# A change to a kernel

A Trainium2 kernel in Tile. Each change is traced through the code before it is run; then its result is given, and at the end why.

## The inputs

The reference program's inputs, by name, type and shape:

~~~text
L0_attn_x: float32 [2, 1024, 256]
L0_attn_Wq: float32 [256, 256]
L0_attn_bq: float32 [256]
L0_attn_Wk: float32 [256, 64]
L0_attn_bk: float32 [64]
L0_attn_Wv: float32 [256, 64]
L0_attn_bv: float32 [64]
L0_attn_Wo: float32 [256, 256]
L0_attn_bo: float32 [256]
L0_ffn_w_gate: int8 [256, 1024]
L0_ffn_w_up: int8 [256, 1024]
L0_ffn_w_down: int8 [1024, 256]
L0_ffn_s_gate: float32 [1024]
L0_ffn_s_up: float32 [1024]
L0_ffn_s_down: float32 [256]
L1_attn_Wq: float32 [256, 2048]
L1_attn_Wk: float32 [256, 2048]
L1_attn_Wv: float32 [256, 2048]
L1_attn_Wa: float32 [256, 16]
L1_attn_ba: float32 [16]
L1_attn_Wb: float32 [256, 16]
L1_attn_bb: float32 [16]
L1_attn_Wg: float32 [256, 2048]
L1_attn_Wo: float32 [2048, 256]
L1_attn_conv_q_w: float32 [2048, 1, 4]
L1_attn_conv_q_b: float32 [2048]
L1_attn_conv_k_w: float32 [2048, 1, 4]
L1_attn_conv_k_b: float32 [2048]
L1_attn_conv_v_w: float32 [2048, 1, 4]
L1_attn_conv_v_b: float32 [2048]
L1_attn_ln_w: float32 [128]
L1_attn_ln_b: float32 [128]
L1_ffn_up_weight: float32 [1024, 256]
L1_ffn_down_weight: float32 [256, 1024]
L1_ffn_up_scale: float32 [1024]
L1_ffn_down_scale: float32 [256]
L1_ffn_output_scale: float32 [1]
~~~

## The kernel

This version passes the check below. Parts that the changes do not touch are left out, as marked.

~~~python
from contextlib import ExitStack
from functools import partial
from itertools import chain
import numpy as np
import concourse.bass as bass
import concourse.tile as tile
from concourse import mybir
from concourse._compat import with_exitstack
F32 = mybir.dt.float32
F32R = mybir.dt.float32r
I8 = mybir.dt.int8
I32 = mybir.dt.int32
AF = mybir.ActivationFunctionType
ALU = mybir.AluOpType
AX = mybir.AxisListType
PSUM = bass.MemoryType.PSUM
P = 128
B, T, E = 2, 1024, 256
NT = B * T // P
TB = T // P
HQ, HKV, D = 32, 8, 8
G = HQ // HKV
ROW = 32
FF = 1024
NF = FF // P
H, DK, KS = 16, 128, 4
SCALE = DK ** -0.5
HP = 2
NS = H // HP
HT = 512
HC = HT // P
Q = 4
BL = P // Q
SB = BL // 2
U = HP * HC
EPS = 1e-5
NEG = -1e30
def constants():
# ... lines 39 to 43 left out
    cosT = np.tile(np.concatenate([cos, cos], 1).T, (P // D, 1))
    sinT = np.tile(np.concatenate([-sin, sin], 1).T, (P // D, 1))
    causal = np.where(j <= i, 0.0, NEG).astype(np.float32)
    idl = np.broadcast_to(np.eye(SB, dtype=np.float32), (P, SB, SB))
    ib = np.tile(np.eye(BL, dtype=np.float32), (Q, 1))
# ... lines 49 to 59 left out
LEAD, SETTLE, EARLY = 1.7, 0.28, 0.27
SPLIT = 0.75
NEXT = 3
DELAY = 7
FSTEP = 3
GBUFS = 3
AHEAD = 4
START = 29
RAW = 4
NORM, NORM_LAST = 'PDAPDAPD', 'DDADADAA'
UNIT, GAP = 120, 10
AT_ROWS, AT_QUERIES, AT_KC, AT_GATE, AT_GATE_ROWS, AT_SCORES = 1, 31, (42, 52), 61, 70.5, (71, 81)
AT_OUT = 9.5
AT_KEYS, AT_DECAY, AT_TRIANGLE = 91, 113, (131, 141, 146)
AT_BLOCKS, BLOCK_STEP = (44, 52, 145), 2.2
AT_LEVELS = 43, 53, 73, 83, 103, 113, 132, 142
AT_FFN = 24
AT_FINISH, AT_FINISH_LAST, AT_HALF = (41, 51, 101, 111), (31, 41, 71, 76), ((22, 30, 46), (12, 18, 36))
FFN0, FFN1, FFN1_LAST, FFN1_TAIL = 7.6, 22.0, 27.0, 40.0
class Places:
    def __init__(self, te):
        self.te, self.streams, self.count, self.held = te, [], 0, 0
    def add(self, gen, at, base=None, share=None, chain=False):
        self.count += 1
        self.streams.append([at, self.count, gen, at if base is None else base, share, chain])
    def run(self, end, idle=()):
        while True:
            due = sorted(p for p in self.streams if p[0] < end)
            if not due:
                return
            p = due[0]
            if p[5] and self.te.count < self.held + 4:
                p = next((o for o in due if o[4]), p)
            before = self.te.count
            w = next(p[2], None)
            if w is None:
                self.streams.remove(p)
            elif p[4]:
                p[0] += w * UNIT / p[4]
            else:
                p[0] = max(p[0], p[3] + w)
            if p[5] and self.te.count > before:
                self.held = self.te.count
class InLine:
    def __init__(self, tc):
        self.tc, self.strict, self.last, self.count = tc, False, None, 0
    def link(self, made):
        if self.strict and self.last is not None:
            self.tc.add_manual_dep(
                made.ins, self.last.ins.name,
                mybir.DependencyInfo(mybir.DependencyClass.NoSync, mybir.DependencyReason.DATA), reason="order",
            )
        self.last = made
        self.count += 1
        return made
def delta_rule(
    tc, a, w1d, xs, ident, load_tokens, store_tokens, mm3, sub_low, rsqrt, layernorm, open_pool, gx, gates, halves,
    before, out, up_scale, down_scale, te, after,
):
    nc = tc.nc
    left, cols, right, outer = ExitStack(), ExitStack(), ExitStack(), ExitStack()
    cst = open_pool(left, "dcst", "left")
    early = open_pool(left, "dearly", "left", 2)
# ... lines 123 to 125 left out
    dram = left.enter_context(tc.tile_pool(name="ddram", bufs=2, space=bass.MemoryType.DRAM))
    ps_p = open_pool(left, "ps_p", "left", 2, PSUM)
    ps_m = open_pool(left, "ps_m", "left", 2, PSUM)
    def open_late():
        pools["late"] = open_pool(right, "dlate", "right", 2)
        pools["w"] = open_pool(outer, "dw", "right")
        for name, bufs in (("c", 2), ("t", 1), ("l", 1)):
            pools[name] = open_pool(right, "ps_" + name, "right", bufs, PSUM)
    def load(src, shape, name, dtype=F32):
        t = cst.tile(shape, dtype, name=name, tag=name)
        nc.sync.dma_start(out=t, in_=src)
        return t
    def half_tile(pool, tag, bufs):
        return pool.tile([P, HT], F32, name=tag, tag=tag, bufs=bufs)
    def bank(pool, tag, name):
        return pool.tile([P, HT], F32, name=name, tag=tag)
    def q4(t):
        return t.rearrange("p (c t) -> p c t", t=P)
    cw = load(a["conv_w"], [P, 3, H, KS], "cw")
    cb = load(a["conv_b"], [P, 3, H], "cb")
# ... lines 146 to 149 left out
    X = cst.tile([3 * BL, 2 * U, 2 * BL], F32, name="X", tag="X")
    nc.gpsimd.memset(X, 0.0)
    lo = cst.tile([P, 2 * U, BL], F32, name="lo", tag="lo")
    dt = cst.tile([P, 2 * U, BL], F32, name="dt", tag="dt")
# ... lines 154 to 156 left out
    halos = cst.tile([P, 3, H, KS - 1], F32, name="halos", tag="halos")
    ends = cst.tile([P, 3, H, KS - 1], F32, name="ends", tag="ends")
    def decay(hi, hd, which, tag):
        t = half_tile(early if tag == "da" else pools["w"], tag, 2)
        nc.sync.dma_start(out=t, in_=halves[hi]["dec"][which, hd].partition_broadcast(P))
        return t
    def weights(m, s):
        w = []
        for part in range(2):
            pool, name = pools["w"] if m == "g" else x2, f"w{m}{part}"
            t = pool.tile([P, 2, HP * P], F32R, name=name, tag=name, bufs=2 if m == "k" else 1)
            nc.sync.dma_start(
                out=t.bitcast(F32),
                in_=w1d[m, part][:, s * HP * P : (s + 1) * HP * P].rearrange("(k p) f -> p k f", p=P),
            )
            w.append(t)
        return w
    st = [dict() for _ in range(B * 2 * NS)]
    state, lines, copied = [None] * NS, Places(te), []
    ended, solved, updated = [], [], []
    last = B * 2 * NS - 1
    def place(i):
        return divmod(i, NS)
    def project(m, i, h):
        hi, s = place(i)
        if h == 0 and ("w" + m) not in st[i]:
            st[i]["w" + m] = weights(m, s)
        wh, wl = st[i]["w" + m]
        xh, xl = halves[hi]["xh"], halves[hi]["xl"]
        pp = bank(ps_p, "p", "pp")
        hs = slice(h * P, (h + 1) * P)
        for k in range(2):
            mm3(pp, wh[:, k, hs], wl[:, k, hs], xh[:, k, :], xl[:, k, :], k == 0, k == 1)
        return pp
    def carry(n):
        nc.gpsimd.memset(ends[:, n], 0.0)
        for d in range(1, KS):
            part = early.tile([P, H, KS - 1], F32, name="part", tag="tmp")
            w = cw[:, n, :, KS - 1 - d : KS - d].to_broadcast([P, H, d])
            nc.gpsimd.tensor_mul(part[:, :, 0:d], halos[:, n, :, KS - 1 - d :], w)
            nc.gpsimd.tensor_add(ends[:, n, :, 0:d], ends[:, n, :, 0:d], part[:, :, 0:d])
    def conv(m, i, h, pp):
        hi, s = place(i)
# ... lines 200 to 216 left out
        hi, s = place(i)
# ... lines 218 to 230 left out
    def keys(i, t0):
        hi, s = place(i)
        col = halves[hi]["col"]
        pps = [project("k", i, h) for h in range(HP)]
        if i < last:
            st[i + 1]["wk"] = weights("k", place(i + 1)[1])
        for h in range(HP):
            taps = conv("k", i, h, pps[h])
        yield t0 + AT_OUT
        for h in range(HP):
            conv_out("k", i, h, pps[h])
        yield t0 + AT_DECAY - AT_KEYS
        lt = early.tile([P, U, P], F32, name="lt", tag="lt", bufs=4)
        st[i]["lt"] = lt
        nc.gpsimd.memset(lt[:, :, 0:1], 0.0)
        for h in range(HP):
            hd = s * HP + h
            dec = decay(hi, hd, 0, "da")
            d1 = early.tile([P, HC, P], F32, name="d1", tag="raw", bufs=RAW)
            nc.gpsimd.affine_select(
                d1, col[:, :, hd].unsqueeze(2).to_broadcast([P, HC, P]),
                pattern=[[0, HC], [1, P]], compare_op=ALU.is_equal, fill=0.0, base=0, channel_multiplier=-1,
            )
            e = half_tile(early, "at", 10)
            after(
                nc.vector.tensor_tensor_scan(e, dec, d1.rearrange("p c t -> p (c t)"), 0.0, ALU.mult, ALU.add), taps
            )
            st[i]["at", h] = e
            em = early.tile([P, HC], F32, name="em", tag="em", bufs=10)
            nc.gpsimd.tensor_scalar(em, q4(e)[:, :, P - 1], -SCALE, None, ALU.mult)
            st[i]["em", h] = em
        for h in range(HP):
            yield t0 + AT_TRIANGLE[h] - AT_KEYS
            e, k = st[i]["at", h], st[i]["k", h]
            pkk = bank(ps_m, "m", "pkk")
            for c in range(HC):
                t = slice(c * P, (c + 1) * P)
                te.link(nc.tensor.matmul(pkk[:, t], lhsT=k[:, t], rhs=k[:, t], start=True, stop=True))
            nc.vector.scalar_tensor_tensor(
                lt[:, h * HC : (h + 1) * HC, 1:P], q4(pkk)[:, :, 1:P], SCALE, q4(e)[:, :, 0 : P - 1],
                ALU.mult, ALU.mult,
            )
        yield t0 + AT_TRIANGLE[2] - AT_KEYS
        n = i % 2
        if n == 0:
            st[i]["d1"] = dram.tile([Q, 2 * U, BL, BL], F32, name="d1_", tag="d1_")
        else:
            st[i]["d1"] = st[i - 1]["d1"]
        for q in range(Q):
            r = slice(q * BL, (q + 1) * BL)
            nc.sync.dma_start(
                out=st[i]["d1"][q, n * U : (n + 1) * U].rearrange("u j t -> j u t"), in_=lt[r, :, r]
            )
    def split_block(i):
        t = early.tile([P, 2 * SB * SB], F32, name="ll", tag="ll", bufs=1)
        b = lambda n: t[:, n * SB * SB : (n + 1) * SB * SB].rearrange("p (j t) -> p j t", t=SB)
        return b(0), b(1), t
    def blocks(i, psum):
        NB = Q * 2 * U
        ll, tt, dd = split_block(i)
# ... lines 291 to 304 left out
        for j in range(SB - 1):
            n, m = j + 1, SB - 1 - j
            tmp = early.tile([P, 64], F32, name="tmp", tag="tmp")
            tm = tmp[:, 0 : n * m].rearrange("p (c r) -> p c r", r=m)
            with tc.high_priority():
                nc.vector.tensor_mul(
                    tm, wide[:, 0:n, j : j + 1].to_broadcast([P, n, m]),
                    ll[:, j : j + 1, j + 1 : SB].to_broadcast([P, n, m]),
                )
                made = nc.vector.tensor_sub(wide[:, 0:n, j + 1 : SB], wide[:, 0:n, j + 1 : SB], tm)
            yield AT_BLOCKS[1] + BLOCK_STEP * (j + 1)
        solved.append(made)
        with tc.high_priority():
            nc.scalar.copy(tt, wide)
        d2_ = dram.tile([2, Q, 2 * U, SB, SB], F32, name="d2_", tag="d2_")
# ... lines 320 to 328 left out
        yield AT_BLOCKS[2]
        with tc.high_priority():
            made = nc.vector.transpose(dd, dt.rearrange("p u t -> p (u t)"))
            if te.strict and updated:
                after(made, updated[-1])
        st[i]["dd"] = dd.rearrange("p (u t) -> p u t", t=BL)
    def levels(i, psum):
        dd = st[i]["dd"]
        quarter = [slice(q * BL, (q + 1) * BL) for q in range(Q)]
        p0 = bank(*psum, "p0").rearrange("p (u t) -> p u t", t=BL)
        with tc.high_priority():
            for v in range(2 * U):
                for r in quarter:
                    te.link(nc.tensor.matmul(p0[r, v, :], lhsT=lo[r, v, :], rhs=dd[r, v, :], start=True, stop=True))
        n0 = early.tile([P, 2 * U, BL], F32, name="n0", tag="tt", bufs=1)
# ... lines 344 to 364 left out
        A, Z = slice(0, 64), slice(64, 128)
# ... lines 366 to 371 left out
        n1 = early.tile([P, 2 * U, BL], F32, name="n1", tag="tt", bufs=1)
# ... lines 373 to 386 left out
        for n in range(2):
# ... lines 388 to 392 left out
            n3 = early.tile([P, U, 64], F32, name="n3", tag="n3", bufs=1)
# ... lines 394 to 400 left out
    def pair(m, i):
        pps = [project(m, i, h) for h in range(HP)]
        for h in range(HP):
            conv(m, i, h, pps[h])
        if i < last:
            yield AT_OUT
        for h in range(HP):
            conv_out(m, i, h, pps[h])
    def key_rows(i, h):
        k, em = st[i]["k", h], st[i]["em", h]
        pk = bank(ps_m, "m", "pk")
        for c in range(HC):
            t = slice(c * P, (c + 1) * P)
            te.link(nc.tensor.transpose(pk[:, t], k[:, t], ident))
        kc = conv_pool.tile([P, HC, P], F32, name="kc", tag="kc", bufs=4)
        for c in range(HC):
            nc.scalar.activation(kc[:, c, :], q4(pk)[:, c, :], AF.Copy, scale=em[:, c : c + 1])
        st[i]["kc", h] = kc
    def scores(i, h):
        e, k, q = st[i]["at", h], st[i]["k", h], st[i]["q", h]
        pkq = bank(ps_m, "m", "pkq")
        for c in range(HC):
            t = slice(c * P, (c + 1) * P)
            te.link(nc.tensor.matmul(pkq[:, t], lhsT=k[:, t], rhs=q[:, t], start=True, stop=True))
        nc.vector.scalar_tensor_tensor(e, pkq, -SCALE, e, ALU.mult, ALU.mult)
    def decays(i):
        hi, s = place(i)
        st[i]["dg"] = [decay(hi, s * HP + h, 1, "dg") for h in range(HP)]
    def decayed(i, h):
        q, k, gs = st[i]["q", h], st[i]["k", h], st[i]["dg"][h]
        nc.gpsimd.tensor_mul(q4(k)[:, :, 1:P], q4(k)[:, :, 1:P], q4(gs)[:, :, 0 : P - 1])
        nc.gpsimd.tensor_mul(q, q, gs)
    def gate(i):
        st[i]["pg"] = [project("g", i, h) for h in range(HP)]
    def gate_rows(i):
        for h in range(HP):
            g = half_tile(pools["late"], "gt", 5)
            made = nc.scalar.activation(g, st[i]["pg"][h], AF.Tanh, scale=0.5)
            if copied:
                after(made, copied[-1])
            st[i]["gt", h] = g
    def others(i):
        if i != 1:
            for _ in pair("v", i):
                yield AT_ROWS + AT_OUT
            yield AT_QUERIES
            for _ in pair("q", i):
                yield AT_QUERIES + AT_OUT
        for h in range(HP):
            yield AT_KC[h]
            key_rows(i, h)
        if i > 0:
            yield AT_GATE
            decays(i)
            gate(i)
            if i < last:
                yield AT_GATE_ROWS
            gate_rows(i)
        for h in range(HP):
            yield AT_SCORES[h]
            scores(i, h)
            if i > 0:
                decayed(i, h)
    def rest_of_first():
        decays(0)
        for h in range(HP):
            decayed(0, h)
        te.strict, te.last = True, ended[0]
        for m in "vq":
            drain(pair(m, 1))
    def gate_of_first():
        gate(0)
        yield GAP
        gate_rows(0)
    def finish(i, o, m, chunks, places):
        hi, s = place(i)
# ... lines 477 to 479 left out
        if chunks[0] == 0:
            st[i]["wo"] = []
            for part in range(2):
                t = pools["late"].tile([P, HP, E], F32R, name=f"wo{part}", tag=f"wo{part}", bufs=1)
# ... lines 484 to 491 left out
        rs, nb = m[:, :, 2], m[:, :, 3]
        rsqrt(rs, m[:, :, 1], m[:, :, 4], m[:, :, 5], EPS * SCALE * SCALE, nc.gpsimd if i < last else None)
        nc.vector.scalar_tensor_tensor(nb, m[:, :, 0], -1.0, rs, ALU.mult, ALU.mult)
        for c in chunks:
# ... lines 496 to 505 left out
        for h in range(HP):
# ... lines 507 to 514 left out
            yh = pools["late"].tile([P, HT], F32R, name="yh", tag="yh", bufs=2)[:, 0 : nc_ * P]
            yl = pools["late"].tile([P, HT], F32R, name="yl", tag="yl", bufs=2)[:, 0 : nc_ * P]
# ... lines 517 to 534 left out
    def recur(i):
        hi, s = place(i)
        ge = halves[hi]["ge"]
        M = state[s] if hi % 2 else None
        lt = st[i]["lt"]
        o = pools["late"].tile([P, HC, HP, P], F32, name="o", tag="o")
        m = pools["late"].tile([P, HC * HP, 6], F32, name="om", tag="om")
        def moments(c):
            for h in range(HP):
                st6 = pools["late"].tile([P, 6], F32, name="ost", tag="ost")
# ... lines 545 to 554 left out
        for c in range(HC):
# ... lines 556 to 564 left out
            prs = pools["late"].tile([P, HP * P], F32, name="prs", tag="prs")
# ... lines 566 to 575 left out
            wc = pools["late"].tile([P, HP * P], F32, name="wc", tag="wc")
# ... lines 577 to 580 left out
            if hi % 2 == 0 or c < HC - 1:
                pm = bank(pools["c"], "c", "pm")
                keep = dict(tag="S", bufs=NS) if c == HC - 1 else dict(tag="M")
                Mn = pools["late"].tile([P, HP * P], F32, name="M", **keep)
# ... lines 585 to 606 left out
            M = Mn
# ... lines 608 to 610 left out
    def raws(dtype=F32):
        return early.tile([P, KS - 1 + HT], dtype, name="raw", tag="raw", bufs=RAW)[:, 0:HT]
    def last_ffn():
        def ring(tag, shape, dtype=F32R, pool=early):
            bufs = {"k": 10, "at": 10, "lt": 4}.get(tag, 2)
            return pool.tile(shape, dtype, name="s" + tag, tag=tag, bufs=bufs)
# ... lines 617 to 637 left out
        for j, (hi, c0, nc_) in enumerate(pieces):
# ... lines 639 to 691 left out
            for n in range(0, nc_, 2):
# ... lines 693 to 698 left out
                nc.vector.tensor_add(xc, pt, xc)
                layernorm(gx, x, c0 + n, 2, "lf")
                store_tokens(out, hi * HC + c0 + n, xc)
                yield 0.5
    def drain(g):
        for _ in g:
            pass
    for i in range(-AHEAD, last + 1):
        te.strict = i >= 0
        t = i * UNIT
        if i == -2:
            drain(blocks(0, (ps_m, "m")))
            drain(before)
            ended.append(te.last)
        if i == -1:
            drain(keys(3, 0))
            drain(levels(0, (ps_m, "m")))
            open_late()
        if i < -1:
            lines.add(keys(i + AHEAD, 0), t)
        elif i >= 0 and i + AHEAD <= last:
            lines.add(keys(i + AHEAD, AT_KEYS), t + AT_KEYS, t)
        if i == -2:
            lines.add(others(0), t)
        elif i == -1:
            rest_of_first()
        elif 0 <= i < last:
            lines.add(others(i + 1), t + AT_ROWS, t)
        if i == 0:
            lines.add(gate_of_first(), t + AT_ROWS)
        if i >= 0:
            lines.add(recur(i), t, chain=True)
            if i % 2 == 0 and i + 2 <= last:
                lines.add(blocks(i + 2, (pools["l"], "l")), t + AT_BLOCKS[0], t)
            if i % 2 == 1 and i + 1 <= last:
                lines.add(levels(i + 1, (pools["l"], "l")), t + AT_LEVELS[0], t)
        hi, s = place(i + AHEAD + 1)
        if s == 0 and 0 < hi < 2 * B:
            lines.add(gates(hi, raws, (ps_m, "m")), t, share=3.1)
        if i == -AHEAD:
            lines.add(before, t, share=FFN0)
        if i == START:
            ffn1 = last_ffn()
            next(ffn1)
        if i == START + 1:
            lines.add(ffn1, t + AT_FFN, share=FFN1)
        for p in lines.streams:
            if i == last and p[4] == FFN1:
                p[4] = FFN1_LAST
        lines.run(t + UNIT)
    for p in lines.streams:
        if p[4]:
            p[4] = FFN1_TAIL
    lines.run(np.inf)
    for g in (outer, right, cols, left):
        g.close()
@with_exitstack
def tile_two_layers(ctx: ExitStack, tc: tile.TileContext, a, out):
    nc = tc.nc
    te = InLine(tc)
    const = ctx.enter_context(tc.tile_pool(name="const", bufs=1))
    drams = ctx.enter_context(tc.tile_pool(name="drams", bufs=1, space=bass.MemoryType.DRAM))
    xs = drams.tile([B * T, E], F32, name="xs", tag="xs")
    def load(pool, src, shape, dtype=F32, name=None, eng=None):
        t = pool.tile(shape, dtype, name=name, tag=name)
        (eng or nc.sync).dma_start(out=t, in_=src)
        return t
    def load_row(pool, src, n, name):
        t = pool.tile([P, n], F32, name=name, tag=name)
        nc.scalar.dma_start(out=t, in_=src.partition_broadcast(P))
        return t
    def sub_low(eng, lo, full, hi):
        eng.tensor_sub(lo, full, hi)
    ident = const.tile([P, P], F32, name="ident", tag="ident")
    def load_tokens(pool, n, count, bufs=1, tag="xtok"):
        t = pool.tile([P, count, E], F32, name="xtok", tag=tag, bufs=bufs)
        nc.sync.dma_start(out=t, in_=xs[n * P : (n + count) * P, :].rearrange("(n p) e -> p n e", p=P))
        return t
    def store_tokens(dst, n, t):
        nc.sync.dma_start(out=dst[n * P : (n + t.shape[1]) * P, :].rearrange("(n p) e -> p n e", p=P), in_=t)
    def rsqrt(y, var, v, t, eps=EPS, eng=None):
        nc.vector.tensor_scalar(v, var, eps, None, ALU.add)
        nc.vector.tensor_scalar(t.bitcast(I32), v.bitcast(I32), 1, None, ALU.logical_shift_right)
        nc.vector.tensor_scalar(y.bitcast(I32), t.bitcast(I32), -1, 0x5F3759DF, ALU.mult, ALU.add)
        for _ in range(3):
            if eng is None:
                nc.vector.tensor_mul(t, y, y)
                nc.vector.scalar_tensor_tensor(t, t, -0.5, v, ALU.mult, ALU.mult)
                nc.vector.scalar_tensor_tensor(y, t, 1.5, y, ALU.add, ALU.mult)
            else:
                eng.tensor_mul(t, y, y)
                eng.tensor_mul(t, t, v)
                eng.tensor_scalar(t, t, -0.5, 1.5, ALU.mult, ALU.add)
                eng.tensor_mul(y, y, t)
    def layernorm(pool, x, t0, n, tag="ln"):
        m = pool.tile([P, n, 11], F32, name=tag, tag=tag)
        for i in range(n):
            nc.vector.bn_stats(m[:, i, 5:11], x[:, t0 + i, :])
            nc.vector.bn_aggr(m[:, i, 0:2], m[:, i, 5:11])
        rsqrt(m[:, :, 2], m[:, :, 1], m[:, :, 3], m[:, :, 4])
        for i in range(n):
            nc.vector.tensor_scalar(
                x[:, t0 + i, :], x[:, t0 + i, :], m[:, i, 0:1], m[:, i, 2:3], ALU.subtract, ALU.mult
            )
    def transpose_split(psum, tag, x, hi, lo, n, col):
        pt = psum.tile([P, 2, 2 * P], F32, name="pt", tag=tag)
        for k in range(2):
            for i in range(2):
                te.link(nc.tensor.transpose(pt[:, k, i * P : (i + 1) * P], x[:, n + i, k * P : (k + 1) * P], ident))
        nc.scalar.copy(hi[:, :, col : col + 2 * P], pt)
        sub_low(nc.vector, lo[:, :, col : col + 2 * P], pt, hi[:, :, col : col + 2 * P])
    def mm3(out, lhi, llo, rhi, rlo, k0=True, k1=True):
        te.link(nc.tensor.matmul(out, lhsT=lhi, rhs=rhi, start=k0, stop=False))
        te.link(nc.tensor.matmul(out, lhsT=lhi, rhs=rlo, start=False, stop=False))
        te.link(nc.tensor.matmul(out, lhsT=llo, rhs=rhi, start=False, stop=k1))
    def after(later, earlier):
        tc.add_manual_dep(
            later.ins, earlier.ins.name,
            mybir.DependencyInfo(mybir.DependencyClass.NoSync, mybir.DependencyReason.DATA), reason="order",
        )
    anchor = {}
    w1d = {}
    def split_weights(pool):
        for m in "kqvgo":
            for part in range(2):
                shape = [H * P, E] if m == "o" else [E, H * P]
                w1d[m, part] = drams.tile(shape, F32, name=f"w1{m}{part}", tag=f"w1{m}{part}")
        pieces = [(m, c, k) for c in range(0, H * P, 256) for m in "kqvgo" for k in range(2)]
        loaded = []
        def view(t, m, c, k):
            return t[c + k * P : c + (k + 1) * P, :] if m == "o" else t[k * P : (k + 1) * P, c : c + 256]
        split = []
        for n in range(len(pieces) + 2):
            if n < len(pieces):
                f = pool.tile([P, 256], F32, name="wf", tag="wf", bufs=2)
                after(nc.sync.dma_start(out=f, in_=view(a["w1" + pieces[n][0]], *pieces[n])), anchor["mm"])
                loaded.append(f)
            if 0 < n <= len(pieces):
                f = loaded[n - 1]
                hi = pool.tile([P, 256], F32R, name="wfh", tag="wfh", bufs=2)
                lo = pool.tile([P, 256], F32R, name="wfl", tag="wfl", bufs=2)
# ... lines 840 to 848 left out
    def open_pool(group, name, side, bufs=1, space=bass.MemoryType.SB):
        return group.enter_context(tc.tile_pool(name=name, bufs=bufs, side=side, space=space))
    halves = [dict() for _ in range(2 * B)]
    def gates(hi, raw, psum):
        hv = halves[hi]
        xh = hv["xh"] = gx.tile([P, 2, HT], F32R, name="x2h", tag="x2h")
        xl = hv["xl"] = gx.tile([P, 2, HT], F32R, name="x2l", tag="x2l")
        col = hv["col"] = gx.tile([P, HC, H], F32, name="col", tag="col")
        ge = hv["ge"] = gx.tile([P, H, HC], F32, name="ge", tag="ge")
        dec = hv["dec"] = drams.tile([2, H, HT], F32, name=f"dec{hi}", tag=f"dec{hi}")
        bank = lambda name: psum[0].tile([P, HT], F32, name=name, tag=psum[1])
        for i in range(0, HC, 2):
            xp = raw().rearrange("p (n e) -> p n e", e=E)
            n = hi * HC + i
            nc.sync.dma_start(out=xp, in_=xs[n * P : (n + 2) * P, :].rearrange("(n p) e -> p n e", p=P))
            transpose_split(*psum, xp, xh, xl, 0, i * P)
            yield 0.5
        wabs = a["wab"].rearrange("(k p) f -> p k f", p=P)
        wab = [raw(t)[:, 0 : 4 * H].rearrange("p (k f) -> p k f", k=2) for t in (F32, F32R, F32R)]
        nc.sync.dma_start(out=wab[0], in_=wabs)
        nc.gpsimd.dma_start(out=wab[1], in_=wabs)
        sub_low(nc.vector, wab[2], wab[0], wab[1])
        pab = bank("pab")[0 : 2 * H]
        for k in range(2):
            mm3(pab, wab[1][:, k, :], wab[2][:, k, :], xh[:, k, :], xl[:, k, :], k == 0, k == 1)
        ab = raw()[0 : 2 * H]
        nc.scalar.activation(ab, pab, AF.Sigmoid, bias=bab)
        yield 1.3
        pc = bank("pc")[:, 0 : HC * 2 * H].rearrange("p (c h) -> p c h", c=HC)
        for n in range(HC):
            te.link(nc.tensor.transpose(pc[:, n, :], ab[:, n * P : (n + 1) * P], ident[0 : 2 * H, 0 : 2 * H]))
        nc.vector.tensor_scalar(col, pc[:, :, H : 2 * H], SCALE, None, ALU.mult)
        gam = raw()[0 : 2 * H]
        for n in range(HC):
            t = slice(n * P, (n + 1) * P)
            nc.vector.tensor_tensor_scan(
                gam[0:H, t], ab[0:H, t], zero[0:H].to_broadcast([H, P]), 1.0, ALU.mult, ALU.add
            )
        nc.gpsimd.memset(ab[0:H].rearrange("h (c t) -> h c t", t=P)[:, :, 0:1], 0.0)
        nc.sync.dma_start(out=dec[0], in_=ab[0:H])
        nc.sync.dma_start(out=dec[1], in_=gam[0:H])
        dg = raw()[0:H, 0 : H * HC].rearrange("h (g c) -> h g c", c=HC)
        nc.vector.tensor_mul(
            dg, ident[0:H, 0:H].unsqueeze(2).to_broadcast([H, H, HC]),
            gam[0:H].rearrange("h (c t) -> h c t", t=P)[:, :, P - 1].unsqueeze(1).to_broadcast([H, H, HC]),
        )
        pe = bank("pe")[:, 0 : H * HC]
        te.link(nc.tensor.matmul(pe, lhsT=ones, rhs=dg.rearrange("h g c -> h (g c)"), start=True, stop=True))
        nc.vector.tensor_copy(ge, pe.rearrange("p (h c) -> p h c", c=HC))
        yield 0.8
    l0, keep, first = ExitStack(), ExitStack(), ExitStack()
    gx = open_pool(ctx, "gx", "right", 2)
    small = gx.tile([P, 2 * NF], F32, name="small", tag="small", bufs=1)
    bab, zero, down_scale, up_scale = small[0 : 2 * H, 0:1], small[:, 1:2], small[:, 2:4], small[:, NF:]
    nc.vector.memset(zero, 0.0)
    def load_small():
        for d in (
            nc.sync.dma_start(out=bab, in_=a["bab"]),
            nc.sync.dma_start(out=small[:, 4:5], in_=a["out_s"].partition_broadcast(P)),
            nc.sync.dma_start(out=down_scale, in_=a["dn_s"]),
            nc.sync.dma_start(out=up_scale, in_=a["up_s"]),
        ):
            after(d, anchor["mm"])
        nc.gpsimd.tensor_mul(down_scale, down_scale, small[:, 4:5].to_broadcast([P, 2]))
    ones = gx.tile([H, P], F32, name="ones", tag="ones", bufs=1)
    nc.vector.memset(ones, 1.0)
    toks = open_pool(l0, "toks", "right")
    x = toks.tile([P, NT, E], F32, name="x", tag="x")
# ... lines 917 to 919 left out
    dram = keep.enter_context(tc.tile_pool(name="adram", bufs=1, space=bass.MemoryType.DRAM))
# ... lines 921 to 925 left out
    NW = 704
    wsrc = a["wqkv"].rearrange("(k p) f -> p k f", p=P)
    xsrc = a["xT"].rearrange("(k p) t -> p k t", p=P)
    def load_x(b, half):
        cols = slice(b * T + half * 512, b * T + half * 512 + 512)
        xf = work.tile([P, 2, 512], F32, name="xf", tag="xf", bufs=1)
        xh = gx.tile([P, 2, HT], F32R, name="x2h", tag="x2h")
        xl = gx.tile([P, 2, HT], F32R, name="x2l", tag="x2l")
# ... lines 934 to 939 left out
        def split():
            for k in range(2):
                if b == 0:
                    d = nc.scalar.copy(xh[:, k, :], xf[:, k, :])
                    if half:
                        after(d, anchor["t"])
                sub_low(nc.vector, xl[:, k, :], xf[:, k, :], xh[:, k, :])
            return xh, xl
        return split
    whi = wat.tile([P, 2, NW], F32R, name="whi", tag="whi")
    wlo = wat.tile([P, 2, NW], F32R, name="wlo", tag="wlo")
    rope = wat.tile([P, 2, T], F32, name="rope", tag="rope")
    def load_w(c, eng):
        wf = work2.tile([P, 2, c.stop - c.start], F32, name="wf", tag="es", bufs=4)
        eng.dma_start(out=wf, in_=wsrc[:, :, c])
        def split():
            nc.scalar.copy(whi[:, :, c], wf)
            sub_low(nc.vector, wlo[:, :, c], wf, whi[:, :, c])
        return split
    def load_rope(half):
        c = slice(half * 512, half * 512 + 512)
        nc.sync.dma_start(out=rope[:, :, c], in_=a["c_rope"][:, :, c])
# ... lines 962 to 973 left out
    masks = wat.tile([P, 2, P], F32R, name="masks", tag="masks")
    nc.gpsimd.dma_start(out=masks, in_=a["c_mask"])
    ident_4, mask_k = masks[:, 0, :].unsqueeze(1).to_broadcast([P, G, P]), masks[:, 1, :]
    NKT = 3
    kTs = [big.tile([P, G, T], F32R, name=f"kT{i}", tag=f"kT{i}") for i in range(NKT)]
    zo = wat.tile([P, P], F32, name="zo", tag="zo")
    nc.vector.memset(zo, 0.0)
    qds = [[dram.tile([4, G, ROW, T], F32, name=f"qd{b}{i}", tag=f"qd{b}{i}") for i in range(2)] for b in range(B)]
    ads = [[dram.tile([4, G, ROW, T], F32, name=f"ad{b}{i}", tag=f"ad{b}{i}") for i in range(2)] for b in range(B)]
    kds = [dram.tile([HKV, 3 * D, T], F32, name=f"kd{b}", tag=f"kd{b}") for b in range(B)]
    def clear_rows(b, m, kvs=slice(0, 4)):
        n = (kvs.stop - kvs.start) * G * (ROW - 3 * D)
        d = nc.scalar.dma_start(
            out=qds[b][m][kvs, :, 3 * D :, :].rearrange("k g r (n t) -> (k g) r n t", t=P),
            in_=zo[0:n].unsqueeze(1).to_broadcast([n, TB, P]),
        )
        if "mm" in anchor:
            after(d, anchor["mm"])
    clear_rows(0, 0, slice(0, 1))
    def clear_keys(t):
        for g in range(G):
            nc.gpsimd.tensor_copy(t[:, g, :], pat[:, g : g + 1].to_broadcast([P, T]))
    clear_keys(kTs[0])
    vaugs = [big.tile([P, TB, HKV, ROW], F32, name=f"vaug{i}", tag=f"vaug{i}") for i in range(B)]
# ... lines 998 to 1000 left out
    NMX = 3
    mxs = [wat.tile([P, TB, TB // 2, G], F32, name=f"mx{i}", tag=f"mx{i}") for i in range(NMX)]
# ... lines 1003 to 1006 left out
    def project(b, m, half, xs):
        xh, xl = xs
        c0, nr = (192, 448, 0)[m], (P, P, 64)[m]
        c = slice(half * 512, half * 512 + 512)
        tt = []
        pp = ps_s.tile([P, 2, 512], F32, name="pp", tag="s")
        for r in range(2):
            w0 = c0 + r * nr
            for k in range(2):
                n = P if r else nr
                mm3(pp[0:n, r, :], whi[:, k, w0 : w0 + n], wlo[:, k, w0 : w0 + n],
                    xh[:, k, :], xl[:, k, :], k == 0, k == 1)
            t = work.tile([P, 512], F32, name="t", tag="t", bufs=4)
            anchor["t"] = nc.vector.scalar_tensor_tensor(
                t[0:nr], pp[0:nr, r, :], bqk[0:nr, 2 * m + r : 2 * m + r + 1], rope[0:nr, r, c], ALU.add, ALU.mult
            )
            tt.append(t)
        if m == 2:
            if half == 0:
                pool, tag, bufs = (work2, "es", 4) if b == 0 else (work, "xf", 1)
                vts[b] = pool.tile([P, 2, 512], F32, name="vt", tag=tag, bufs=bufs)
            nc.scalar.activation(vts[b][:, half, :], pp[:, 1, :], AF.Identity, bias=bqk[:, 5:6])
        t = tt[0]
        eng = nc.vector if b == 0 and m != 1 else nc.gpsimd
        eng.tensor_add(t[0:nr], t[0:nr], tt[1][0:nr])
        hi = work.tile([P, 512], F32R, name="hi", tag="hi")
        lo = work.tile([P, 512], F32R, name="lo", tag="lo")
        nc.scalar.copy(hi[0:nr], t[0:nr])
        sub_low(eng, lo[0:nr], t[0:nr], hi[0:nr])
        hf, lf = hi.bitcast(F32), lo.bitcast(F32)
        if m < 2:
            for s, src in enumerate((hf, hf, lf)):
                nc.sync.dma_start(
                    out=qds[b][m][:, :, s * D : s * D + D, c].rearrange("k g r t -> (k g) r t"), in_=src
                )
        else:
            for s, src in enumerate((hf, lf, hf)):
                nc.sync.dma_start(out=kds[b][:, s * D : s * D + D, c], in_=src[0:64, :])
    def values(b, half):
        pv = ps_e.tile([P, 4, P], F32, name="pv", tag="e")
        for i in range(4):
            te.link(nc.tensor.transpose(pv[:, i, :], vts[b][:, half, i * P : (i + 1) * P], ident))
        nc.vector.tensor_copy(
            vaugs[b][:, half * 4 : half * 4 + 4, :, 0:D], pv[:, :, 64:P].rearrange("p i (h d) -> p i h d", d=D)
        )
    def maxima(b, kv):
        kT = kTs[(b * HKV + kv) % NKT]
        qd = qds[b][kv // 4][kv % 4].rearrange("g r t -> (g r) t")
        qT = big.tile([P, T], F32R, name="qT", tag="qT", bufs=3)
# ... lines 1056 to 1064 left out
        for it in range(TB):
            q_ = qT[:, it * P : (it + 1) * P]
            for j0 in range(0, it + 1, 2):
                n = min(2, it + 1 - j0)
                ps = ps_s.tile([P, 2, 512], F32, name="ps", tag="s")
# ... lines 1070 to 1089 left out
    def settle(kT, qT, mx, t0=0, nt=TB):
        c = slice(t0 * P, (t0 + nt) * P)
        nm = work.tile([P, TB, G], F32, name="nm", tag="nm")[:, 0:nt, :]
# ... lines 1093 to 1095 left out
        mp = work.tile([P, 2 * G * TB], F32, name="mp", tag="mp")[:, 0 : 2 * G * nt]
# ... lines 1097 to 1100 left out
        pt = ps_e.tile([64, P], F32, name="pt", tag="e")[0 : 2 * G * nt]
        te.link(nc.tensor.transpose(pt, mp, ident))
        mr = work.tile([64, P], F32R, name="mr", tag="mr", bufs=1)[0 : 2 * G * nt]
# ... lines 1104 to 1109 left out
    def settle_next():
        b, kv = min(settling)
        kT, qT, mx = settling.pop((b, kv))
        if (b, kv) == (0, 0):
            settle(kT, qT, mx, TB // 2, TB // 2)
        else:
            settle(kT, qT, mx)
        ready[b, kv] = qT, kT
    def attend(b, kv, done):
        qT, kT = ready.pop((b, kv))
        for ih in range(2):
            av = ps_av.tile([P, 512], F32, name="av", tag="av")
            njb = 4 * ih + 4
            for jb in range(njb):
                i0 = max(jb * P, ih * 512)
                w = (ih + 1) * 512 - i0
                es = work2.tile([P, G, 512], F32, name="es", tag="es", bufs=4)
                exps = []
                n = 512 // w
                for g0 in range(0, G, n):
                    ps = ps_e.tile([P, 512], F32, name="ps", tag="e")
# ... lines 1131 to 1149 left out
    def weigh(b, kv, ih, jb, av, es, i0, w, n, done, exps=None):
# ... lines 1151 to 1158 left out
        if jb == njb - 1:
            avs = work2.tile([P, 512], F32, name="avs", tag="avs", bufs=1)
# ... lines 1161 to 1165 left out
    def heads_out(b, m, ih, last):
        c = slice(ih * 512, (ih + 1) * 512)
        ad = ads[b][m][:, :, :, c]
        if ih == 0:
            yTs[b, m] = work2.tile([P, T], F32, name="yT", tag="yT")
        yT = yTs[b, m][:, c]
        rd = work2.tile([P, 512], F32, name="rd", tag="rd", bufs=1)
# ... lines 1173 to 1176 left out
        else:
            den = work2.tile([64, P], F32, name="den", tag="den", bufs=1)
# ... lines 1179 to 1183 left out
    def residual(b):
        if b == 0:
            wout["w"] = wout_pool.tile([P, 2, E], F32, name="wo0", tag="wo0")
            wout["b"] = wout_pool.tile([P, E], F32, name="bo", tag="bo")
# ... lines 1188 to 1196 left out
    def layer_out(b, ih):
        for n in range(4 * ih, 4 * ih + 4):
            po = ps_e.tile([P, E], F32, name="po", tag="e")
            for k in range(2):
                te.link(nc.tensor.matmul(
                    po, lhsT=yTs[b, k][:, n * P : (n + 1) * P], rhs=wout["w"][:, k, :], start=(k == 0), stop=(k == 1)
                ))
            nc.vector.tensor_add(x[:, b * TB + n, :], po, x[:, b * TB + n, :])
        layernorm(gx, x, b * TB + 4 * ih, 4)
# ... lines 1206 to 1246 left out
                def done(ih, b=b, kv=kv):
                    if kv % 4 == 3:
                        heads_out(b, kv // 4, ih, b == B - 1 and kv == HKV - 1 and ih == 1)
                    if kv == HKV - 1:
                        late.append([DELAY, b, ih])
# ... lines 1252 to 1261 left out
    def open_ffn(group):
        wfp = open_pool(group, "wffn", "right")
        tiles = []
        for name, shape in (("w_gate", [P, 2, FF]), ("w_up", [P, 2, FF]), ("w_down", [P, NF, E])):
            t = wfp.tile(shape, F32R, name=name, tag=name)
# ... lines 1267 to 1270 left out
        half, both = [wfp.tile([P, NF], F32, name=name, tag=name) for name in ("half", "both")]
        nc.vector.tensor_scalar(half, s_gate, 0.5, None, ALU.mult)
        nc.vector.tensor_mul(both, half, s_up)
        s_down = load_row(wfp, a["s_down"], E, "s_down")
# ... lines 1275 to 1277 left out
        def new(tag, shape, bufs, dtype=F32):
            return pool.tile(shape, dtype, name=tag, tag=tag, bufs=bufs)
        def block(n):
# ... lines 1281 to 1285 left out
            po = [ps_o.tile([P, E], F32, name="po", tag="o") for _ in range(2)]
            for f in range(NF + 2):
                if f < NF:
                    ph = ps_h.tile([P, 2, 2 * P], F32, name="ph", tag="h")
                    fs = slice(f * P, (f + 1) * P)
                    for r, w in enumerate((w_gate, w_up)):
                        for k in range(2):
                            for i in range(2):
                                te.link(nc.tensor.matmul(
                                    ph[:, r, :], lhsT=w[:, k, fs], rhs=xp[i][:, k, :],
                                    start=(k == 0 and i == 0), stop=(k == 1 and i == 1),
                                ))
                    h, hh, hl = (
                        new("fh", [P, 2 * P], 2), new("fhh", [P, 2 * P], 4, F32R), new("fhl", [P, 2 * P], 4, F32R)
                    )
                    gt, one = new("fg", [P, 2 * P], 2), slice(f, f + 1)
                    if n < TB:
                        nc.scalar.activation(gt, ph[:, 0, :], AF.Tanh, scale=half[:, one])
                        nc.vector.scalar_tensor_tensor(gt, gt, 1.0, ph[:, 0, :], ALU.add, ALU.mult)
                        nc.vector.scalar_tensor_tensor(h, ph[:, 1, :], both[:, one], gt, ALU.mult, ALU.mult)
                        nc.vector.tensor_copy(hh, h)
# ... lines 1307 to 1313 left out
                if f >= 2:
                    g = f - 2
                    for i in range(2):
                        for r, h in enumerate(hs[g]):
                            te.link(nc.tensor.matmul(
                                po[i], lhsT=h[:, i * P : (i + 1) * P], rhs=w_down[:, g, :],
                                start=(g == 0 and r == 0), stop=(g == NF - 1 and r == 1),
                            ))
                    yield 0.43
            for i in range(2):
                y = new("fy", [P, E], 2)
                nc.vector.tensor_mul(y, po[i], s_down)
                nc.vector.tensor_add(x[:, n + i, :], y, x[:, n + i, :])
            layernorm(pool, x, n, 2)
            store_tokens(xs, n, x[:, n : n + 2, :])
            yield 0.2
        def run(blocks):
            for n in blocks:
                yield from block(n)
        gpool = open_pool(gate_group, "graw", "right", GBUFS)
        def gate0():
            return gates(0, lambda t=F32: gpool.tile([P, HT], t, name="graw", tag="graw"), (ps_h, "h"))
        return run, gate0
    one_, two_, wts_ = first_pass(), second_pass(), split_weights(work)
    ffn0, ffn_group, gate_group = None, ExitStack(), ExitStack()
    p1 = p2 = 0.0
    steps = -SPLIT * 4
    while two_ is not None:
        if settling and min(settling)[0] * HKV + min(settling)[1] < p2 + SETTLE:
            settle_next()
        if one_ is not None and p1 < p2 + (LEAD if p2 >= EARLY else EARLY):
            w = next(one_, None)
            steps += SPLIT
            while steps >= 1:
                next(wts_, None)
                steps -= 1
            if w is None:
# ... lines 1351 to 1360 left out
        else:
            w = next(two_, None)
            if w is None:
                two_ = None
            else:
                p2 += w
            if ffn0:
                for _ in range(FSTEP):
                    next(part0, None)
    for _ in part0:
        pass
    gate_group.close()
    keep.close()
    def rest():
        yield from ffn0(range(TB, NT, 2))
        ffn_group.close()
        l0.close()
    delta_rule(
        tc, a, w1d, xs, ident, load_tokens, store_tokens, mm3, sub_low, rsqrt, layernorm, open_pool, gx, gates, halves,
        rest(), out, up_scale, down_scale, te, after,
    )
def kernel(**inp):
    import concourse.bacc as bacc
    from concourse.bass_utils import run_bass_kernel_spmd
    def cols(v):
        return v.reshape(-1, P).T
    def words(v):
        return np.ascontiguousarray(v).view(np.int32)
    def turned(w):
        s = w.shape
        w = w.reshape(s[:-1] + (-1, 2, D // 2))
        return np.concatenate([w[..., 1:2, :], w[..., 0:1, :]], axis=-2).reshape(s)
    l0 = lambda n: np.asarray(inp["L0_" + n])
    l1 = lambda n: np.asarray(inp["L1_" + n])
    x = l0("attn_x").reshape(B * T, E)
    wq, wk = l0("attn_Wq"), l0("attn_Wk")
    bq, bk = l0("attn_bq"), l0("attn_bk")
    pad = lambda v: np.concatenate([v, v])
    arrays = {
        "x": x,
        "xT": x.T,
        "wqkv": np.concatenate([wk, turned(wk), l0("attn_Wv"), wq[:, :P], turned(wq)[:, :P], wq[:, P:], turned(wq)[:, P:]], axis=1),
        "bqk": np.stack([bq[:P], turned(bq)[:P], bq[P:], turned(bq)[P:], pad(bk), np.concatenate([turned(bk), l0("attn_bv")])], axis=1),
        "wo0": l0("attn_Wo"),
        "bo": l0("attn_bo"),
        "w_gate": words(l0("ffn_w_gate")),
        "w_up": words(l0("ffn_w_up")),
        "w_down": words(l0("ffn_w_down")),
        "s_gate": cols(l0("ffn_s_gate")),
        "s_up": cols(l0("ffn_s_up")),
        "s_down": l0("ffn_s_down"),
        "w1q": l1("attn_Wq"),
        "w1k": l1("attn_Wk"),
        "w1v": l1("attn_Wv"),
        "w1g": l1("attn_Wg"),
        "w1o": l1("attn_Wo"),
        "wab": np.concatenate([l1("attn_Wa"), l1("attn_Wb")], axis=1),
        "bab": np.concatenate([l1("attn_ba"), l1("attn_bb")]).reshape(2 * H, 1),
        "conv_w": np.stack([l1(f"attn_conv_{m}_w").reshape(H, P, KS) for m in "qkv"]).transpose(2, 0, 1, 3),
        "conv_b": np.stack([l1(f"attn_conv_{m}_b").reshape(H, P) for m in "qkv"]).transpose(2, 0, 1),
        "ln_w": l1("attn_ln_w").reshape(P, 1),
        "ln_b": l1("attn_ln_b").reshape(P, 1),
        "up": l1("ffn_up_weight").T,
        "dn": l1("ffn_down_weight").T,
        "up_s": cols(l1("ffn_up_scale")),
        "dn_s": cols(l1("ffn_down_scale")),
        "out_s": l1("ffn_output_scale"),
    }
    arrays.update(constants())
    nc = bacc.Bacc("TRN2", target_bir_lowering=False, num_devices=1)
    feed, aps = {}, {}
    for name, v in arrays.items():
        v = np.ascontiguousarray(v)
        feed["in_" + name] = v
        aps[name] = nc.dram_tensor("in_" + name, v.shape, mybir.dt.from_np(v.dtype), kind="ExternalInput").ap()
    out = nc.dram_tensor("out_0", (B * T, E), F32, kind="ExternalOutput").ap()
    with tile.TileContext(nc, schedule_with_timeline_sim=True) as tc:
        tile_two_layers(tc, aps, out)
    r = run_bass_kernel_spmd(nc, [feed], core_ids=[0])
    return r.results[0]["out_0"].reshape(B, T, E)
~~~

## The check

Each version is built for the chip and then run in the instruction-level simulator with its race detector on. The run must end, and the outputs must be finite and agree with the reference within bounds. A version can fail by a data race, a semaphore race, a deadlock, NaN or inf, wrong values, a read of memory that it has not written, or a refusal by the build. The simulator fills memory that was never written with NaN and refuses most reads of bytes that still belong to an earlier tile. Tile gives a tile its slot at its first write; tiles of one tag take their slots in the order in which the code first writes them, while other ready work may be reordered; a deadlock over slots is found when the kernel is built. The race detector takes semaphore waits and drains, with what follows from them, as order. Queue order serves between TensorE's matmuls and transposes, except in the row-tile case below; on another engine it does not order a compute instruction's write after an earlier compute instruction's read, whatever the distance. It also counts as data races, when nothing orders them, two engines on one PSUM bank and 32-partition quadrant, reads included; two matmuls from different row tiles of one tiling mode into one bank and quadrant; and two Pool instructions in which different Q7 cores both read or both write the same 16 partitions, the cores being counted from each operand's start partition. A wait on an engine's compute instruction covers its earlier compute instructions. Most reads of SBUF or PSUM bytes last written under another tensor's name are refused, padding included.

## Change 1, to the kernel above

~~~diff
--- before.py
+++ after.py
@@ -1,4 +1,4 @@
-from contextlib import ExitStack
+from contextlib import ExitStack, nullcontext
 from functools import partial
 from itertools import chain
 import numpy as np
@@ -114,7 +114,7 @@
         return made
 def delta_rule(
     tc, a, w1d, xs, ident, load_tokens, store_tokens, mm3, sub_low, rsqrt, layernorm, open_pool, gx, gates, halves,
-    before, out, up_scale, down_scale, te, after,
+    before, out, up_scale, down_scale, te, after, anchor,
 ):
     nc = tc.nc
     left, cols, right, outer = ExitStack(), ExitStack(), ExitStack(), ExitStack()
@@ -307,10 +307,12 @@
             tmp = early.tile([P, 64], F32, name="tmp", tag="tmp")
             tm = tmp[:, 0 : n * m].rearrange("p (c r) -> p c r", r=m)
             with tc.high_priority():
-                nc.vector.tensor_mul(
+                made = nc.vector.tensor_mul(
                     tm, wide[:, 0:n, j : j + 1].to_broadcast([P, n, m]),
                     ll[:, j : j + 1, j + 1 : SB].to_broadcast([P, n, m]),
                 )
+                if j == 0 and te.strict:
+                    after(made, anchor["norm"])
                 made = nc.vector.tensor_sub(wide[:, 0:n, j + 1 : SB], wide[:, 0:n, j + 1 : SB], tm)
             yield AT_BLOCKS[1] + BLOCK_STEP * (j + 1)
         solved.append(made)
@@ -426,10 +428,12 @@
     def decays(i):
         hi, s = place(i)
         st[i]["dg"] = [decay(hi, s * HP + h, 1, "dg") for h in range(HP)]
-    def decayed(i, h):
+    def decayed(i, h, which="kq"):
         q, k, gs = st[i]["q", h], st[i]["k", h], st[i]["dg"][h]
-        nc.gpsimd.tensor_mul(q4(k)[:, :, 1:P], q4(k)[:, :, 1:P], q4(gs)[:, :, 0 : P - 1])
-        nc.gpsimd.tensor_mul(q, q, gs)
+        if "k" in which:
+            nc.gpsimd.tensor_mul(q4(k)[:, :, 1:P], q4(k)[:, :, 1:P], q4(gs)[:, :, 0 : P - 1])
+        if "q" in which:
+            nc.gpsimd.tensor_mul(q, q, gs)
     def gate(i):
         st[i]["pg"] = [project("g", i, h) for h in range(HP)]
     def gate_rows(i):
@@ -463,11 +467,15 @@
                 decayed(i, h)
     def rest_of_first():
         decays(0)
-        for h in range(HP):
-            decayed(0, h)
+        for which in "kq":
+            for h in range(HP):
+                decayed(0, h, which)
         te.strict, te.last = True, ended[0]
         for m in "vq":
             drain(pair(m, 1))
+        ks = keys(AHEAD, AT_KEYS)
+        next(ks)
+        lines.add(ks, next(ks), 0)
     def gate_of_first():
         gate(0)
         yield GAP
@@ -716,16 +724,17 @@
             open_late()
         if i < -1:
             lines.add(keys(i + AHEAD, 0), t)
-        elif i >= 0 and i + AHEAD <= last:
+        elif i > 0 and i + AHEAD <= last:
             lines.add(keys(i + AHEAD, AT_KEYS), t + AT_KEYS, t)
         if i == -2:
             lines.add(others(0), t)
         elif i == -1:
+            drain(gates(1, raws, (ps_m, "m")))
             rest_of_first()
         elif 0 <= i < last:
             lines.add(others(i + 1), t + AT_ROWS, t)
         if i == 0:
-            lines.add(gate_of_first(), t + AT_ROWS)
+            lines.add(gate_of_first(), t + AT_QUERIES)
         if i >= 0:
             lines.add(recur(i), t, chain=True)
             if i % 2 == 0 and i + 2 <= last:
@@ -733,7 +742,7 @@
             if i % 2 == 1 and i + 1 <= last:
                 lines.add(levels(i + 1, (pools["l"], "l")), t + AT_LEVELS[0], t)
         hi, s = place(i + AHEAD + 1)
-        if s == 0 and 0 < hi < 2 * B:
+        if s == 0 and 1 < hi < 2 * B:
             lines.add(gates(hi, raws, (ps_m, "m")), t, share=3.1)
         if i == -AHEAD:
             lines.add(before, t, share=FFN0)
@@ -790,16 +799,17 @@
                 eng.tensor_mul(t, t, v)
                 eng.tensor_scalar(t, t, -0.5, 1.5, ALU.mult, ALU.add)
                 eng.tensor_mul(y, y, t)
-    def layernorm(pool, x, t0, n, tag="ln"):
+    def layernorm(pool, x, t0, n, tag="ln", eng=None):
         m = pool.tile([P, n, 11], F32, name=tag, tag=tag)
         for i in range(n):
             nc.vector.bn_stats(m[:, i, 5:11], x[:, t0 + i, :])
             nc.vector.bn_aggr(m[:, i, 0:2], m[:, i, 5:11])
-        rsqrt(m[:, :, 2], m[:, :, 1], m[:, :, 3], m[:, :, 4])
+        rsqrt(m[:, :, 2], m[:, :, 1], m[:, :, 3], m[:, :, 4], eng=eng)
         for i in range(n):
-            nc.vector.tensor_scalar(
+            made = nc.vector.tensor_scalar(
                 x[:, t0 + i, :], x[:, t0 + i, :], m[:, i, 0:1], m[:, i, 2:3], ALU.subtract, ALU.mult
             )
+        return made
     def transpose_split(psum, tag, x, hi, lo, n, col):
         pt = psum.tile([P, 2, 2 * P], F32, name="pt", tag=tag)
         for k in range(2):
@@ -1320,12 +1330,13 @@
                                 start=(g == 0 and r == 0), stop=(g == NF - 1 and r == 1),
                             ))
                     yield 0.43
-            for i in range(2):
-                y = new("fy", [P, E], 2)
-                nc.vector.tensor_mul(y, po[i], s_down)
-                nc.vector.tensor_add(x[:, n + i, :], y, x[:, n + i, :])
-            layernorm(pool, x, n, 2)
-            store_tokens(xs, n, x[:, n : n + 2, :])
+            with tc.high_priority() if n == NT - 2 else nullcontext():
+                for i in range(2):
+                    y = new("fy", [P, E], 2)
+                    nc.vector.tensor_mul(y, po[i], s_down)
+                    nc.vector.tensor_add(x[:, n + i, :], y, x[:, n + i, :])
+                anchor["norm"] = layernorm(pool, x, n, 2, eng=nc.gpsimd)
+                store_tokens(xs, n, x[:, n : n + 2, :])
             yield 0.2
         def run(blocks):
             for n in blocks:
@@ -1377,7 +1388,7 @@
         l0.close()
     delta_rule(
         tc, a, w1d, xs, ident, load_tokens, store_tokens, mm3, sub_low, rsqrt, layernorm, open_pool, gx, gates, halves,
-        rest(), out, up_scale, down_scale, te, after,
+        rest(), out, up_scale, down_scale, te, after, anchor,
     )
 def kernel(**inp):
     import concourse.bacc as bacc
~~~

### Trace

1. Hunks in order.
- `nullcontext` is imported, and `delta_rule` gains `anchor`.
- `blocks`: the first multiply (`j == 0`, strict) gets a NoSync edge from `anchor["norm"]`.
- `decayed` gains `which`; `rest_of_first` scales both k tiles, then both q tiles.
- `rest_of_first` also starts `keys(4, 91)`: tags `p`, `wk`, `k`, `far`, PSUM pool `ps_p`.
- `keys(i + AHEAD, AT_KEYS)` is now added for `i > 0` only.
- `gates(1, ...)` is drained at i = -1 (tags `raw`, `m`, `x2h`, `x2l`, `col`, `ge`), and the later share-driven start now needs `1 < hi`.
- `gate_of_first` moves from 1 to 31.
- `layernorm` takes `eng` and returns its last instruction. The FFN block passes `nc.gpsimd`, stores `anchor["norm"]`, and runs its last tail at high priority.

2. Can `anchor["norm"]` be missing or point forward? `blocks(0)` is drained at i = -2, where `te.strict = i >= 0` is False, so the `and` skips the lookup. `drain(before)` follows and runs blocks n = 8, 10, 12, 14, each setting the key. The next call is `blocks(2)` at i = 0, with strict True, and the value is from n = 14. Both ends are `nc.vector` instructions (`tensor_scalar`, then `tensor_mul`), so the edge runs from an older instruction to a newer one on one engine. No cycle arises, and data waits are still Tile's.

3. Is `rsqrt` on GpSimd legal in the FFN? The operands are columns of `m = pool.tile([P, n, 11], F32, ...)`, taken from a `pool` whose opening is left out. `bn_stats` writes columns 5:11 and `bn_aggr` columns 0:2. `rsqrt` writes v in column 3, t in 4 and y in 2 on VectorE. The `eng` branch then does three rounds of `t=y*y; t=t*v; t=-0.5t+1.5; y=y*t`, the same Newton formula. The Trainium skill says GpSimd cannot access PSUM; the other tiles of this pool, such as `fy`, are fed to ordinary SBUF work, and `x` is an SBUF tile in `toks`. Each Pool operand starts at partition 0 with 128 partitions, so each core reads what it wrote itself. Crossings between VectorE and Pool go through the tile `m`, which Tile tracks.

4. Does the high-priority tail break slot order? `n == NT - 2` is 14, the last of range(8, 16, 2). The block holds no yield, so the context closes before another stream runs. Tags `fy` and the layernorm tag `ln` are still first written in code order, whatever the priority. The reads of `po[i]` depend on the final `stop=True` matmuls. No forward dependency appears.

5. `gates(1)` at i = -1: are its inputs ready? It reads xs tiles n = 4 and 6, rows 512 to 1023, stored by the FFN over the first TB tiles; all FFN generators are drained by i = -2. `xs` is one DRAM tile, so the load is ordered after the stores. `bab`, `zero`, `ones` and `ident` were written before `gates(0)` used them. `raws` is defined above the loop and `early` is open.

6. Do the `gx` rings hold two halves? Tags `x2h`, `x2l`, `col` and `ge` have bufs = 2. `gates(0)` holds one slot and `gates(1)` takes the other, which for `x2h` and `x2l` was previously used by the last `load_x`. `gates(2)` starts at i = 11 (place(16)) and takes half 0's slot; the last k projection of half 0 is keys(7), in unit 3, and v, q and g of unit 7 are coded by unit 7. That order is as before.

7. `raw` has 4 slots. In `gates(1)`: xp, xp, three wab, then ab, gam, dg. When ab needs a fourth slot the xp tiles are finished. gam is slot-shared with a wab tile whose reader, the `mm3` group behind pab, precedes ab. `m` has 2 banks: pt, pt, pab, pc, pe pass through in turn, each evacuated. Every release depends on earlier-coded work.

8. TensorE order: strict is False during `gates(1)`, then `te.strict, te.last = True, ended[0]`. The v(1), q(1) and k(4) projections chain from `ended[0]`. Could a chained matmul wait on something later? Their `p` banks are freed by the previous pair's `conv` and `conv_out`, coded earlier. `conv` bodies are left out. Groups in `p` are whole 512-column banks with `start` on the first matmul, so no shared zero region arises.

9. `keys(4, 91)` by hand: i = 4 gives hi 0, s 4. `st[4]["wk"]` comes from `keys(3, 0)`, drained earlier at i = -1. It loads `st[5]["wk"]` into the other of two `wk` slots. The first `next` stops at 100.5; the second runs `conv_out` and yields 113, before `lt` (4 slots, holding units 0 to 3) is allocated. `k` is given 10 slots in `ring`, and units 0 to 4 are five pairs. `lines.add(ks, 113, 0)` does not run in `run(0)`; in unit 0 it resumes, then goes to 131, 141, 146 with base 0, the former times. Removing i = 0 from the loop avoids a duplicate.

10. `decayed` reordering: the four multiplies touch k(0), q(0) and the two `dg` tiles, all still live. `scores(0, h)` ran in `others(0)`, before the scaling. `key_rows(0, h)` also ran there. Values are unchanged.

11. Is the gate of unit 0 written too late? `gate(0)` is at 31 and `gate_rows(0)` at 41. `AT_FINISH` begins at 41. If a finish stream of unit 0 first runs at 41, sorting by `[at, count]` puts `gate_of_first` first, as it was added before `recur(0)` could add anything. Where `recur` launches `finish`, and where `gt` is read, is left out. Unit 1's `gate` is at 61, after the `p` banks and the single `wg` slots are consumed; `gt` has 5 slots for 4 tiles.

12. Every new edge points backwards, and moved reads have earlier-coded writers. The riskiest new access is the read of unit 0's `gt` after its postponed write, which the tie at 41 and the lower count appear to close; the printed lines cannot settle it fully. Next is `keys(4)` ahead of its time, closed by stopping before `lt`. No race, stale read or slot cycle shows, so the forecast is a pass.

Verdict before the run: it passes the check (chance of passing: 82 in 100).

### Result

The version passed the check. It also gave the right result on a Trainium2 chip.

## Why change 1 passed

A near version deadlocked:

~~~text
DeadlockException: Deadlock detected!
Tile lt_9075 (needed by I-9076, InstMemset from kernel.py::245) is waiting for a slot of tag 'lt' (without tag= or offset=, a tile's tag is its name) of pool 'dearly' (bufs=4); all of that tag's slots are held by lt_7384, lt_7577, lt_8417, lt_8556.
Tile wv0_10000 (needed by I-10001, InstDMACopy from kernel.py::168) is waiting for a slot of tag 'wv0' (without tag= or offset=, a tile's tag is its name) of pool 'dx' (bufs=1); all of that tag's slots are held by wv0_9357.
[cut]
~~~

From that version to this one:

~~~diff
--- before.py
+++ after.py
@@ -474,5 +474,5 @@
         for m in "vq":
             drain(pair(m, 1))
-        ks = keys(AHEAD, 0)
+        ks = keys(AHEAD, AT_KEYS)
         next(ks)
         lines.add(ks, next(ks), 0)
~~~

The narrowest place is the early start of `keys(4)`. Tag `lt` has `bufs=4`, and units 0 to 3 fill it before `rest_of_first`. The fifth `lt` is first written by `nc.gpsimd.memset(lt[:, :, 0:1], 0.0)`, after the second yield, `t0 + AT_DECAY - AT_KEYS`.

With `keys(AHEAD, AT_KEYS)` that yield gives 91 + 113 - 91 = 113, and the later stops are 131, 141 and 146, where the loop placed them before. `recur(0)` takes `lt = st[i]["lt"]` and has had most of unit 0 by then.

With `keys(AHEAD, 0)` the stops are 22, 40, 50 and 55. The memset is coded at 22. The message shows `lt_9075`, needed by `InstMemset`, waiting while four `lt` tiles hold every slot. The fifth tile of that tag is `keys(4)`'s.

Likely cycle: the write to `lt` also empties `pkk`, so tag `m` banks stay held, the strict TensorE chain stalls, and the remaining `recur(0)` work that would free unit 0's `lt` sits behind it. The stalled `wv0_10000` fits a blocked chain of projections. The lines of `recur` that read `lt` are left out.

The rule comes from the message and the stated slot order: a slot's new tile must not be coded ahead of chained work that frees it where that work sits behind something in the chain that waits for the new tile.

The trace in hindsight. The forecast was right. Step 9 decided it: it counted four `lt` slots holding units 0 to 3, and stops at 113, 131, 141 and 146, all confirmed. It did not ask what frees unit 0's `lt`, and step 12 ranked this place second, behind `gt`.

Step 7 is loose once and false once. "ab needs a fourth slot" holds only as the fourth beside the three `wab` tiles: `ab` is the sixth `raw` tile of `gates(1)`. "a wab tile whose reader, the `mm3` group": four tiles before `gam` is `wab[0]`, whose only reader is `sub_low`.

Step 2 is false where it lets `drain(before)` run blocks 8 to 14: `before` joins `lines` at i = -4, so the drain at i = -2 only finishes what is left. The key is still set before `blocks(2)`.

Steps 3, 8 and 11 rested partly on left-out lines: the FFN `pool` opening, `conv`, and the reader of `gt`. The pass settles these doubts for the simulator, and the chip run gave the right result.

To carry over. When a generator that allocates from a full ring is started earlier, recompute each resume time and check that its first write to the ring is coded after the work that frees the oldest slot, especially where a strict order chain joins the two.
